# A change to a kernel

A Trainium2 kernel in raw Bass. Each change is traced through the code before it is run; then its result is given, and at the end why.

## The inputs

From the reference program:

~~~python
kernel_name = 'mk_xattn_seq_d4_seqx_r8_3c2079'
~~~

The reference program's inputs, by name, type and shape:

~~~text
x: float32 [8, 128, 256]
ctx_2048: float32 [8, 128, 256]
mask_Bx1xSxS2_ff0: float32 [8, 1, 128, 128]
mask_1x1xSxS2_fc1: float32 [1, 1, 128, 128]
mask_Bx1xSxS2_ff1: float32 [8, 1, 128, 128]
L0_xattn_Wqkv0: float32 [3072, 128]
L0_xattn_Wqkv1: float32 [3072, 128]
L0_xattn_Winj0: float32 [3072, 128]
L0_xattn_Winj1: float32 [3072, 128]
L0_xattn_Wo: float32 [128, 1024]
L0_xattn_bo: float32 [128]
L0_xattn_r_w_bias: float32 [16, 64]
L1_xattn_Wq: float32 [256, 256]
L1_xattn_bq: float32 [256]
L1_xattn_Wk: float32 [256, 64]
L1_xattn_bk: float32 [64]
L1_xattn_Wv: float32 [256, 64]
L1_xattn_bv: float32 [64]
L1_xattn_Wo: float32 [256, 256]
L1_xattn_bo: float32 [256]
L1_xattn_gamma: float32 [256]
L1_xattn_beta: float32 [256]
L2_xattn_ln1_scale: float32 [256]
L2_xattn_ln1_offset: float32 [256]
L2_xattn_wq1: float32 [256, 2048]
L2_xattn_bq1: float32 [2048]
L2_xattn_wk1: float32 [256, 2048]
L2_xattn_bk1: float32 [2048]
L2_xattn_wv1: float32 [256, 2048]
L2_xattn_bv1: float32 [2048]
L2_xattn_wo1: float32 [2048, 256]
L2_xattn_bo1: float32 [256]
L2_xattn_bias_k1: float32 [1, 1, 16, 128]
L2_xattn_bias_v1: float32 [1, 1, 16, 128]
L2_xattn_ln2_scale: float32 [256]
L2_xattn_ln2_offset: float32 [256]
L2_xattn_wq2: float32 [256, 2048]
L2_xattn_bq2: float32 [2048]
L2_xattn_wk2: float32 [256, 2048]
L2_xattn_bk2: float32 [2048]
L2_xattn_wv2: float32 [256, 2048]
L2_xattn_bv2: float32 [2048]
L2_xattn_wo2: float32 [2048, 256]
L2_xattn_bo2: float32 [256]
L2_xattn_bias_k2: float32 [1, 1, 16, 128]
L2_xattn_bias_v2: float32 [1, 1, 16, 128]
L2_xattn_ln_mlp_scale: float32 [256]
L2_xattn_ln_mlp_offset: float32 [256]
L2_xattn_w_fc1: float32 [256, 1024]
L2_xattn_b_fc1: float32 [1024]
L2_xattn_w_fc2: float32 [1024, 256]
L2_xattn_b_fc2: float32 [256]
L3_xattn_ln1_s: float32 [256]
L3_xattn_ln1_b: float32 [256]
L3_xattn_w_qkv: float32 [256, 768]
L3_xattn_b_qkv: float32 [768]
L3_xattn_w_ao: float32 [256, 256]
L3_xattn_b_ao: float32 [256]
L3_xattn_ln2_s: float32 [256]
L3_xattn_ln2_b: float32 [256]
L3_xattn_w_q: float32 [256, 256]
L3_xattn_b_q: float32 [256]
L3_xattn_w_kv: float32 [256, 512]
L3_xattn_b_kv: float32 [512]
L3_xattn_w_co: float32 [256, 256]
L3_xattn_b_co: float32 [256]
L3_xattn_ln3_s: float32 [256]
L3_xattn_ln3_b: float32 [256]
L3_xattn_w1: float32 [256, 1024]
L3_xattn_b1: float32 [1024]
L3_xattn_w2: float32 [1024, 256]
L3_xattn_b2: float32 [256]
~~~

## The kernel

This version passes the check below. Parts that the changes do not touch are left out, as marked.

~~~python
from contextlib import ExitStack
import numpy as np
import concourse.bass as bass
from concourse import mybir
F32 = mybir.dt.float32
F32R = mybir.dt.float32r
ALU = mybir.AluOpType
ACT = mybir.ActivationFunctionType
AX = mybir.AxisListType
P = 128
B = 8
D = 256
# ... lines 13 to 28 left out
class Shared:
    def __init__(self, nc, ctx, ins):
# ... lines 31 to 41 left out
        self.big, self.split = alias([("big", [P, 8192])], 8192, "split_sources", [P, 2, 2, KC, T])
# ... lines 43 to 96 left out
def wait(e, count, value):
    if isinstance(count, Count):
# ... lines 99 to 101 left out
class Ring:
    def __init__(self, kinds, depth):
        self.kinds, self.depth = kinds, depth
    def before(self, n, i):
        m = n - self.depth
        if m < 0:
            if isinstance(i, int) and i == 0:
# ... lines 109 to 114 left out
class Layer0:
    SCALE = 64 ** -0.5
    QK = [(q, half, chunk) for q in range(2) for half in range(2) for chunk in range(2)]
    PACK = 12 * P + 1
    def __init__(self, g):
# ... lines 120 to 159 left out
        flat = [[g.split[:, m, k, :, :].rearrange("p c t -> p (c t)") for k in range(2)] for m in range(2)]
# ... lines 161 to 197 left out
    def pe(self, e):
# ... lines 199 to 205 left out
        def project_qk(p, groups=range(8)):
            if groups[0] == 0:
                e.wait_ge(self.w_lo, 4 * (p + 1))
            for n in groups:
                q, half, chunk = self.QK[n]
                claim(n, p)
                if isinstance(p, int) and p == 0 and n < 3:
                    e.wait_ge(self.src_lo, 4 if n < 2 else 8)
                bs, ls = slice(4 * half, 4 * half + 4), slice(chunk * P, chunk * P + P)
# ... lines 215 to 218 left out
        def project_v(b, p):
            if b >= 2:
                e.wait_ge(self.v_ready, 8 * p + b - 1)
            elif not (isinstance(p, int) and p == 0):
# ... lines 223 to 236 left out
        def transposes(u, jt, p):
            if jt == 0:
# ... lines 239 to 242 left out
                if not (isinstance(p, int) and p == 0 and u == 0):
# ... lines 244 to 251 left out
        def context(u, h, p):
            if h == 0:
# ... lines 254 to 257 left out
                if not (isinstance(p, int) and p == 0 and u == 0):
# ... lines 259 to 264 left out
        def output(u, p, first):
# ... lines 266 to 268 left out
            e.matmul(g.acc[u // 2][:, (u % 2) * D:(u % 2) * D + D], self.wo, g.cx[:, u % 2, :],
                     start=first and u % 2 == 0, stop=True, skip_group_check=True)\
                .then_inc(self.acc_done, 1)
        def steps(slots, p, first):
            for s in slots:
# ... lines 274 to 282 left out
                if 0 <= s - 4 < B:
                    output(s - 4, p, first)
# ... lines 285 to 292 left out
        def pair(p, first):
            for t in range(4):
                steps([B + t], p - 1, first)
# ... lines 296 to 317 left out
    def act(self, e):
        g = self.g
        bank = g.pS
        def high_sources():
            for half in range(2):
                for m, src in enumerate((self.z, self.u)):
                    if half == 0:
                        e.wait_ge((self.z_loaded, self.u_loaded)[m], 16)
                    for b in (4 * half, 4 * half + 2):
# ... lines 327 to 331 left out
        def high_qk(p, groups=range(8)):
            for n in groups:
                q, half, chunk = self.QK[n]
                e.wait_ge(self.s_full, 24 * p + n + 1)
                src = bank[n % 2][:, :].rearrange("p (b l) -> p b l", b=4)
                bs, ls = slice(4 * half, 4 * half + 4), slice(chunk * P, chunk * P + P)
# ... lines 338 to 347 left out
        def exps(u, it, p):
            e.wait_ge(self.nmax, 16 * p + 2 * u + it + 1)
            e.wait_ge(self.s_full, 24 * p + 8 + 2 * u + it + 1)
            if not isinstance(p, int) or p > 0 or u >= 4:
# ... lines 352 to 400 left out
    def dve(self, e):
# ... lines 402 to 422 left out
        def evacuate_c(u, p):
            e.wait_ge(self.c_full, 8 * p + u + 1)
            if not (isinstance(p, int) and p == 0 and u < 2):
# ... lines 426 to 448 left out
        def low_qk(p, groups=range(8)):
            for n in groups:
                q, half, chunk = self.QK[n]
                high = 12 * p + (n if q == 0 else 4 + 2 * (n - 4))
                e.wait_ge(self.qk_hi, high + 1)
                src = bank[n % 2][:, :].rearrange("p (b l) -> p b l", b=4)
                bs, ls = slice(4 * half, 4 * half + 4), slice(chunk * P, chunk * P + P)
# ... lines 456 to 459 left out
                else:
                    for h in range(2):
                        rows = slice(64 * h, 64 * h + 64)
                        if h == 1:
                            e.wait_ge(self.qk_hi, high + 2)
# ... lines 465 to 474 left out
        for half in range(2):
            for m, src in enumerate((self.z, self.u)):
                for b in (4 * half, 4 * half + 2):
# ... lines 478 to 482 left out
                if half == 0:
# ... lines 484 to 532 left out
        def pair(p, more):
            for u in range(B):
                e.wait_ge(self.rec, 16 * p + 2 * u + 1)
                e.tensor_tensor(self.E[:, u % 4, 0, :, :], self.E[:, u % 4, 0, :, :],
                                self.st[:, 3, u % 4, 0, :].unsqueeze(2).broadcast_to([P, 2, D]),
                                ALU.mult).then_inc(self.norm0, 1)
                if more and u >= 4:
                    e.wait_ge(self.w_hi, 2 * p + 3 + (u - 4) // 2)
                    low_weights(u - 4)
        pair(0, True)
        with e.Fori(1, NPAIR - 1) as p:
            pair(p, True)
        pair(NPAIR - 1, False)
GROUPS = B // 2
def row_stats(s, e, k):
    for b in (2 * k, 2 * k + 1):
        wait(e, s.x_ready[0], s.x_ready[1](b))
        e.bn_stats(s.bn[:, b, :], s.g.x[:, b, :]).then_inc(s.stats.sem, 1)
    for b in (2 * k, 2 * k + 1):
        wait(e, s.stats, b + 1)
        e.bn_aggr(s.mv[:, b, :], s.bn[:, b, :]).then_inc(s.aggr.sem, 1)
def row_rstd(s, e, k):
    two = slice(2 * k, 2 * k + 2)
    wait(e, s.aggr, 2 * k + 2)
    e.tensor_scalar(s.ve[:, two], s.mv[:, two, 1], s.eps, None, ALU.add).then_inc(s.veps.sem, 1)
    wait(e, s.veps, k + 1)
    e.tensor_tensor(s.rs[:, two], s.ve[:, two], s.g.eps[:, 1:2].broadcast_to([P, 2]), ALU.pow)\
        .then_inc(s.rstd.sem, 1)
class NormT:
    def __init__(self, g, name, dst, x_ready, prev, norm=None, split=False):
        self.g, self.dst, self.x_ready, self.prev, self.norm = g, dst, x_ready, prev, norm
        self.split = split
        if split:
            (self.hi, self.lo) = g.counts("norm_t_split", high_ready=B, low_ready=B)
        (self.stats, self.aggr, self.veps, self.rstd, self.h, self.t_full, self.done) = g.counts(
            "norm_t" if norm else "plain_t", stats_ready=B, mean_var_ready=B, var_eps_ready=GROUPS,
            rstd_ready=GROUPS, normalised_ready=B, transposed_in_bank=B, transposed_ready=B)
        self.bn = g.st[:, 64:112].rearrange("p (b k) -> p b k", b=B)
        self.mv = g.st[:, 112:128].rearrange("p (b k) -> p b k", b=B)
        self.ve = g.st[:, 128:136]
        self.rs = g.st[:, 136:144]
        self.eps = 1e-5
        self.banks = [g.pT, g.pC]
    def sp(self, e):
        pass
    def dve(self, e):
        if not self.norm:
            return
        for k in range(GROUPS + 1):
            if k < GROUPS:
                row_stats(self, e, k)
            if k >= 1:
                wait(e, self.rstd, k)
                for c in (2 * k - 2, 2 * k - 1):
                    if c >= 4:
                        wait(e, self.t_full, c - 3)
                    e.tensor_scalar(self.g.hn[:, c % 4, :], self.g.x[:, c, :], self.mv[:, c, 0:1],
                                    self.rs[:, c:c + 1], ALU.subtract, ALU.mult)\
                        .then_inc(self.h.sem, 1)
    def pool(self, e):
        if not self.norm:
            return
        for k in range(GROUPS):
            row_rstd(self, e, k)
            if self.split and k >= 2:
                self.low(e, k - 2)
        if self.split:
            self.low(e, GROUPS - 2)
            self.low(e, GROUPS - 1)
    def low(self, e, k):
        for b in (2 * k, 2 * k + 1):
            wait(e, self.hi, b + 1)
            hi, lo = (self.g.split[:, 1, part, :, b * P:b * P + P] for part in range(2))
# ... lines 606 to 615 stand in the diff
                wait(e, self.x_ready[0], self.x_ready[1](b))
            if b >= 2:
                wait(e, self.done, b - 1)
            for c in range(KC):
                src = g.hn[:, b % 4, c * P:c * P + P] if self.norm else g.x[:, b, c * P:c * P + P]
                mm = e.transpose(self.banks[b % 2][:, c * P:c * P + P], src, g.ident)
            mm.then_inc(self.t_full.sem, 1)
    def act(self, e):
        g = self.g
        for b in range(B):
            wait(e, self.t_full, b + 1)
            bank = self.banks[b % 2]
            if self.norm:
                scale, offset = self.norm
                for c in range(KC):
                    i = e.activation(self.dst[:, c, b * P:b * P + P], bank[:, c * P:c * P + P],
                                     ACT.Identity, scale=scale[:, c:c + 1], bias=offset[:, c:c + 1])
            else:
                i = e.activation(self.dst[:, :, b * P:b * P + P],
                                 bank[:, 0:D].rearrange("p (c t) -> p c t", c=KC), ACT.Copy)
            i.then_inc(self.done.sem, 1)
            if self.split and b >= 1:
                self.high(e, b - 1)
        if self.split:
            self.high(e, B - 1)
    def high(self, e, b):
        wait(e, self.done, b + 1)
        ts = slice(b * P, b * P + P)
        e.activation(self.g.split[:, 1, 0, :, ts], self.dst[:, :, ts], ACT.Copy).then_inc(self.hi.sem, 1)
    def read_x(self):
        return (self.h, B) if self.norm else (self.t_full, B)
    def drained(self, batches=B):
        return [(self.done, batches)] + ([(self.lo, batches)] if self.split else [])
class SplitContext:
    def __init__(self, g, free):
        self.g, self.free = g, free
        self.hi, self.lo = g.sem("context_high_ready"), g.sem("context_low_ready")
    def sp(self, e):
        pass
    pe = pool = sp
    def act(self, e):
        g = self.g
        for sem, value in self.free:
            wait(e, sem, value)
        for c in range(KC):
            for half in range(2):
                ts = slice(half * HALF, half * HALF + HALF)
                e.activation(g.split[:, 0, 0, c, ts], g.cT[:, c, ts], ACT.Copy).then_inc(self.hi, 1)
    def dve(self, e):
        g = self.g
        for c in range(KC):
            for half in range(2):
                ts = slice(half * HALF, half * HALF + HALF)
                e.wait_ge(self.hi, 2 * c + half + 1)
                e.tensor_tensor(g.split[:, 0, 1, c, ts], g.cT[:, c, ts],
                                g.split[:, 0, 0, c, ts].bitcast(F32), ALU.subtract).then_inc(self.lo, 1)
    def drained(self):
        return [(self.lo, 4)]
class Project:
    def __init__(self, g, name, prev, w_loaded, q_src, kv_src, wq, wk, wv, bq, bk, bv, groups,
                 keys_ahead=False):
        self.g, self.prev, self.w_loaded, self.keys_ahead = g, prev, w_loaded, keys_ahead
        self.srcs, self.ws, self.bs = (kv_src, q_src), (wk, wq), (bk, bq)
        self.kv_src, self.wv, self.bv, self.groups = kv_src, wv, bv, groups
        (self.full, self.qk, self.vs, self.ones) = g.counts(
            "project", projection_in_bank=16, q_k_ready=8, v_ready=B, v_ones_set=2)
        self.qT = g.qT[:, :].rearrange("p (m t) -> p m t", m=2)
        self.kT = g.kT[:, 0:2 * T].rearrange("p (m t) -> p m t", m=2)
        self.vx = g.big[:, 4096:8192].rearrange("p (b g n) -> p b g n", b=B, g=4)
        self.banks = g.acc
    def sp(self, e):
        pass
# ... lines 688 to 693 stand in the diff
            for m in range(2):
                if n >= 4:
                    wait(e, self.qk, n - 3)
                for c in range(KC):
                    mm = e.matmul(self.banks[n % 4][:, :], self.ws[which][:, c, m * P:m * P + P],
                                  self.srcs[which][:, c, half * HALF:half * HALF + HALF],
                                  start=c == 0, stop=c == KC - 1)
                mm.then_inc(self.full.sem, 1)
                n += 1
    def pe(self, e):
        for sem, value in self.half_prev + self.w_loaded:
            wait(e, sem, value)
        if not self.keys_ahead:
            self.project(e, 0)
        self.project(e, 1)
        width = self.wv.shape[2]
        for b in range(B):
            if b < 4:
                wait(e, self.qk, 5 + b)
            else:
                wait(e, self.vs, b - 3)
            for c in range(KC):
                mm = e.matmul(self.banks[b % 4][:, 0:width], self.kv_src[:, c, b * P:b * P + P],
                              self.wv[:, c, :], start=c == 0, stop=c == KC - 1)
            mm.then_inc(self.full.sem, 1)
    def evacuate(self, e, which):
        n, dst = 4 * which, (self.kT, self.qT)[which]
        for half in range(2):
            for m in range(2):
                wait(e, self.full, n + 1)
                e.activation(dst[:, m, half * HALF:half * HALF + HALF], self.banks[n % 4][:, :],
                             ACT.Identity, bias=self.bs[which][:, m:m + 1]).then_inc(self.qk.sem, 1)
                n += 1
    def act(self, e):
        if not self.keys_ahead:
            self.evacuate(e, 0)
        self.evacuate(e, 1)
    def dve(self, e):
        n = 64 * self.groups
        wait(e, self.ones, 2)
        for b in range(B):
            wait(e, self.full, 8 + b + 1)
            e.tensor_tensor(self.vx[:, b, 0:self.groups, 0:64],
                            self.banks[b % 4][:, 0:n].rearrange("p (g n) -> p g n", g=self.groups),
                            self.bv[:, 0:n].rearrange("p (g n) -> p g n", g=self.groups),
                            ALU.add).then_inc(self.vs.sem, 1)
    def pool(self, e):
        for sem, value in self.prev:
            wait(e, sem, value)
        e.memset(self.vx[:, :, 0:self.groups, 64:65], 1.0).then_inc(self.ones.sem, 1)
        wait(e, self.ones, 1)
        e.memset(self.vx[:, :, 0:self.groups, 65:128], 0.0).then_inc(self.ones.sem, 1)
    def drained(self):
        return [(self.qk, 8), (self.vs, B), (self.ones, 2)]
class SmallHeads:
    def __init__(self, g, name, project, hd, scale, multiply, masks_ready):
        self.g, self.hd, self.scale, self.multiply = g, hd, scale, multiply
        self.keys_ready = [(project.qk, 4)]
        self.q_ready = [(project.qk, 8)]
        self.v_ready = [(project.vs, B), (project.ones, 2)]
        self.masks_ready = masks_ready
        self.one_mask = False
        self.G = (8 if hd == 8 else 4)
        self.per_tile = self.G // 2
        self.heads = g.head8 if hd == 8 else g.head16
        self.N = B * self.G
        (self.keys, self.s_full, self.scaled, self.masked, self.min, self.exp,
         self.t_full, self.pt, self.c_full, self.rec, self.done) = g.counts(
            "small_heads", keys_masked=self.N, scores_in_bank=self.N,
            scores_scaled=self.N, scores_masked=self.N if multiply else 0, min_ready=self.N,
            exp_ready=self.N, transposed_in_bank=self.N, probsT_ready=self.N,
            context_in_bank=self.N, recip_ready=self.N, context_ready=self.N)
        if not multiply:
# ... lines 767 to 862 left out
    def dve(self, e):
# ... lines 864 to 866 left out
        for s in range(self.N + 5):
# ... lines 868 to 884 left out
            if n >= 0:
# ... lines 886 to 892 left out
                step, first = (P, hd * gr) if hd == 8 else (P + hd, 0)
                src = bass.AP(tensor=bank, offset=first, ap=[[512, P], [step, 4], [1, hd]])
# ... lines 895 to 898 left out
    def drained(self):
        return [(self.done, self.N), (self.pt, self.N)]
class OutProject:
# ... lines 902 to 944 left out
            if b >= 2:
                wait(e, self.o_full, b - 1)
            e.activation(g.cx[:, b % 2, :], self.bT[b % 2][:, 0:D], ACT.Copy).then_inc(self.cx.sem, 1)
    def dve(self, e):
        g = self.g
        for b in range(B):
            wait(e, self.xb, b + 1)
            wait(e, self.o_full, b + 1)
            e.tensor_tensor(g.x[:, b, :], self.bO[b % 2][:, 0:D], g.x[:, b, :], ALU.add)\
                .then_inc(self.x.sem, 1)
    def drained(self):
        return [(self.x, B), (self.cx, B)]
class NormRows:
    def __init__(self, g, name, x_ready, eps, gamma, beta):
        self.g, self.x_ready, self.eps, self.gamma, self.beta = g, x_ready, eps, gamma, beta
        (self.stats, self.aggr, self.veps, self.rstd, self.scaled, self.x) = g.counts(
            "norm_rows", stats_ready=B, mean_var_ready=B, var_eps_ready=GROUPS, rstd_ready=GROUPS,
            scaled_ready=B, x_ready=B)
        self.bn = g.st[:, 64:112].rearrange("p (b k) -> p b k", b=B)
        self.mv = g.st[:, 112:128].rearrange("p (b k) -> p b k", b=B)
        self.ve = g.st[:, 128:136]
        self.rs = g.st[:, 136:144]
    def sp(self, e):
        pass
    pe = act = sp
    def dve(self, e):
        g = self.g
        for k in range(GROUPS + 1):
            if k < GROUPS:
                row_stats(self, e, k)
                for b in (2 * k, 2 * k + 1):
                    wait(e, self.aggr, b + 1)
                    e.scalar_tensor_tensor(out=g.x[:, b, :], in0=g.x[:, b, :],
                                           scalar=self.mv[:, b, 0:1], in1=self.gamma,
                                           op0=ALU.subtract, op1=ALU.mult).then_inc(self.scaled.sem, 1)
            if k >= 1:
                wait(e, self.rstd, k)
                for b in (2 * k - 2, 2 * k - 1):
                    wait(e, self.scaled, b + 1)
                    e.scalar_tensor_tensor(out=g.x[:, b, :], in0=g.x[:, b, :],
                                           scalar=self.rs[:, b:b + 1], in1=self.beta,
                                           op0=ALU.mult, op1=ALU.add).then_inc(self.x.sem, 1)
    def pool(self, e):
        for k in range(GROUPS):
            row_rstd(self, e, k)
class Mlp:
    def __init__(self, g, name, prev, func, b1, b2, x_read, ins_names, w_free):
        self.g, self.prev, self.func, self.b1, self.b2, self.x_read = g, prev, func, b1, b2, x_read
        self.ins_names, self.w_free = ins_names, w_free
        (self.w_loaded, self.xb, self.f_full, self.gelu, self.o_full, self.x) = g.counts(
            "mlp", weights_loaded=32, x_plus_bias_ready=B, hidden_in_bank=16,
            gelu_ready=16, output_in_bank=B, x_ready=B)
        self.gT = g.big[:, :].rearrange("p (f t) -> p f t", f=8)
        self.bO = [g.pS[0], g.pS[1], g.pT, g.pC]
    def sp(self, e):
        pass
    def load(self, e):
        g = self.g
        for sem, value in self.w_free:
            wait(e, sem, value)
        e.dma_start(g.w1[:, :, :], g.ins[self.ins_names[0]]).then_inc(self.w_loaded.sem, 16)
        e.dma_start(g.w2[:, :, :], g.ins[self.ins_names[1]]).then_inc(self.w_loaded.sem, 16)
    def pool(self, e):
        wait(e, *self.x_read)
        for b in range(B):
            e.tensor_tensor(self.g.x[:, b, :], self.g.x[:, b, :], self.b2, ALU.add)\
                .then_inc(self.xb.sem, 1)
    def pe(self, e):
        g = self.g
        wait(e, self.w_loaded, 32)
        n = 0
        for half in range(2):
# ... lines 1017 to 1022 stand in the diff
                    mm = e.matmul(g.acc[n % 4][:, :], g.w1[:, c, f * P:f * P + P],
                                  g.hT[:, c, half * HALF:half * HALF + HALF],
                                  start=c == 0, stop=c == KC - 1)
                mm.then_inc(self.f_full.sem, 1)
                n += 1
        for b in range(B):
            wait(e, self.gelu, 8 if b < 4 else 16)
            if b >= 4:
                wait(e, self.x, b - 3)
            for f in range(8):
                mm = e.matmul(self.bO[b % 4][:, 0:D], self.gT[:, f, b * P:b * P + P], g.w2[:, f, :],
                              start=f == 0, stop=f == 7)
            mm.then_inc(self.o_full.sem, 1)
    def act(self, e):
        n = 0
        for half in range(2):
            for f in range(8):
                wait(e, self.f_full, n + 1)
                e.activation(self.gT[:, f, half * HALF:half * HALF + HALF], self.g.acc[n % 4][:, :],
                             self.func, bias=self.b1[:, f:f + 1]).then_inc(self.gelu.sem, 1)
                n += 1
    def dve(self, e):
        g = self.g
        for b in range(B):
            wait(e, self.xb, b + 1)
            wait(e, self.o_full, b + 1)
            e.tensor_tensor(g.x[:, b, :], self.bO[b % 4][:, 0:D], g.x[:, b, :], ALU.add)\
                .then_inc(self.x.sem, 1)
    def drained(self):
        return [(self.x, B), (self.gelu, 16)]
class CrossAttention:
    SCALE = 128 ** -0.5
    PACK = 3 * KC * D + 6
    def __init__(self, g, name, layer, prev, x_read, bo, w_free, wo_free):
        self.g, self.layer, self.prev, self.x_read, self.bo = g, layer, prev, x_read, bo
        self.w_free, self.wo_free = w_free, wo_free
        (self.w_loaded, self.bv_loaded, self.wo_loaded, self.bvx, self.bk, self.xb,
         self.s_full, self.s_free, self.v_full, self.v_ready, self.t_full, self.pt, self.c_full,
         self.ctx, self.acc_done, self.q_bias, self.nmax, self.rec, self.norm, self.x,
         self.w_hi, self.w_lo) = g.counts(
            "cross", pair_weights_loaded=16 * NPAIR, value_rows_loaded=16 * NPAIR,
            wo_loaded=16 * NPAIR, value_bias_ready=NPAIR, learnt_key_ready=2 * NPAIR,
            x_plus_bias_ready=B, s_bank_full=16 * NPAIR, s_bank_free_by_act=16 * NPAIR, values_in_bank=8 * NPAIR,
            values_ready=8 * NPAIR, t_bank_full=8 * NPAIR, probsT_ready=8 * NPAIR,
            c_bank_full=8 * NPAIR, ctx_ready=8 * NPAIR, acc_units_done=8 * NPAIR,
            scaled_q_bias_ready=NPAIR, negmax_ready=8 * NPAIR, recip_ready=8 * NPAIR,
            probs_normalised=8 * NPAIR, x_ready=B, weights_high_ready=2 * NPAIR,
            weights_low_ready=2 * NPAIR)
        self.w = g.wS[:, :, :].rearrange("p k (q c n) -> p k q c n", q=3, c=KC)
        self.bias = g.wA[:, 3 * KC * D:self.PACK]
        self.wo = g.wB[:, 0:2 * D].rearrange("p (h n) -> p h n", h=2)
        self.bias_v = g.wB[:, 2 * D:2 * D + 2]
        self.qT = g.qT[:, :].rearrange("p (h t) -> p h t", h=2)
        self.kT = g.kT[:, :].rearrange("p (h b t) -> p h b t", h=2, b=B)
        self.E = g.E[:, :, 0:2 * (P + 1)].rearrange("p n (h t) -> p n h t", h=2)
        self.PT = g.PT[:, :, 0:D].rearrange("p n (h t) -> p n h t", h=2)
        self.st = g.st[:, 192:224].rearrange("p (k n h) -> p k n h", k=4, n=4)
        self.qb = g.st[:, 224:226]
        self.ring = Ring(["act"] * 16, 2)
    def sp(self, e):
        at = Layer0.at
        w, rows, wo = self.sources()
        with e.Fori(1, NPAIR) as p:
            wait(e, self.v_ready, 8 * p)
            self.load_w(e, at(w, p), rows[bass.ds(p, 1)])
            wait(e, self.acc_done, 8 * p)
            self.load_wo(e, at(wo, p))
    def sources(self):
        return (self.g.ins[f"{k}{self.layer}"] for k in ("l2_w_", "l2_bv_", "l2_wo_"))
    def load_first(self, e):
        w, rows, wo = self.sources()
        for sem, value in self.w_free:
            wait(e, sem, value)
        self.load_w(e, w[0:1].rearrange("a p n -> (a p) n"), rows[0:1])
        for sem, value in self.wo_free:
            wait(e, sem, value)
        self.load_wo(e, wo[0:1].rearrange("a p n -> (a p) n"))
    def load_w(self, e, w, rows):
        g = self.g
        e.dma_start(g.wA[:, 0:self.PACK], w).then_inc(self.w_loaded.sem, 16)
        e.dma_start(g.bv[:, :, :].rearrange("p k n -> p (k n)"), rows.broadcast_to([P, 2 * D]))\
            .then_inc(self.bv_loaded.sem, 16)
    def project(self, e, which, p=0):
        g = self.g
        if which == 0:
# ... lines 1108 to 1113 stand in the diff
            for h in range(2):
                self.claim(e, n, p)
                for i, (c, kw, ks) in enumerate(PARTS):
                    mm = e.matmul(g.pS[n % 2][:, :], self.w[:, kw, 1 - which, c, h * P:h * P + P],
                                  g.split[:, which, ks, c, half * HALF:half * HALF + HALF],
                                  start=i == 0, stop=i == len(PARTS) - 1)
                mm.then_inc(self.s_full.sem, 1)
                n += 1
    def claim(self, e, n, p):
        need = self.ring.before(n, p)
        if need is not None:
            wait(e, self.s_free, need[1])
    def evacuate(self, e, which, p=0):
        n = 4 * which
        for half in range(2):
            for h in range(2):
                wait(e, self.s_full, 16 * p + n + 1)
                bank = self.g.pS[n % 2]
                if which == 0:
                    i = e.activation(self.kT[:, h, 4 * half:4 * half + 4, 0:P],
                                     bank[:, :].rearrange("p (b t) -> p b t", b=4),
                                     ACT.Identity, bias=self.bias[:, 2 + h:3 + h])
                else:
                    if n == 4:
                        wait(e, self.q_bias, p + 1)
                    i = e.activation(self.qT[:, h, half * HALF:half * HALF + HALF], bank[:, :],
                                     ACT.Identity, bias=self.qb[:, h:h + 1], scale=self.SCALE)
                i.then_inc(self.s_free.sem, 1)
                n += 1
    def load_wo(self, e, wo):
        e.dma_start(self.g.wB[:, :], wo).then_inc(self.wo_loaded.sem, 16)
    def pe(self, e):
        g = self.g
        bank = g.pS
        def project_v(b, p):
            if b >= 2:
                wait(e, self.v_ready, 8 * p + b - 1)
            elif not (isinstance(p, int) and p == 0):
                wait(e, (self.pt, self.ctx)[b], 8 * p)
            if b == 0:
                wait(e, self.w_lo, 2 * p + 2)
            for i, (c, kw, ks) in enumerate(PARTS):
                mm = e.matmul((g.pT, g.pC)[b % 2][:, 0:D], g.split[:, 0, ks, c, b * P:b * P + P],
                              self.w[:, kw, 2, c, :], start=i == 0, stop=i == len(PARTS) - 1)
            mm.then_inc(self.v_full.sem, 1)
        def scores(u, p):
            self.claim(e, 8 + u, p)
            if u == 0:
                wait(e, self.s_free, 16 * p + 8)
                wait(e, self.bk, 2 * p + 2)
            for h in range(2):
                mm = e.matmul(bank[u % 2][:, h * (P + 1):(h + 1) * (P + 1)],
                              self.qT[:, h, u * P:u * P + P], self.kT[:, h, u, :],
                              start=True, stop=True)
            mm.then_inc(self.s_full.sem, 1)
        def transposes(u, p):
            wait(e, self.norm, 8 * p + u + 1)
            if u == 0:
                wait(e, self.v_ready, 8 * p + 7)
            if not (isinstance(p, int) and p == 0 and u == 0):
                wait(e, self.pt, 8 * p + u)
            for h in range(2):
                mm = e.transpose(g.pT[:, h * P:h * P + P], self.E[:, u % 4, h, 0:P], g.ident)
            mm.then_inc(self.t_full.sem, 1)
        def context(u, p):
            wait(e, self.pt, 8 * p + u + 1)
            if u == 0:
                wait(e, self.v_ready, 8 * p + 8)
            if not (isinstance(p, int) and p == 0 and u == 0):
                wait(e, self.ctx, 8 * p + u)
            for h in range(2):
                mm = e.matmul(g.pC[:, h * P:h * P + P], g.v[:, u, h * P:h * P + P],
                              self.PT[:, u % 2, h, :], start=True, stop=True)
            mm.then_inc(self.c_full.sem, 1)
        def output(u, p, first):
# ... lines 1189 to 1191 left out
            for h in range(2):
                mm = e.matmul(g.acc[u // 2][:, (u % 2) * D:(u % 2) * D + D],
                              g.cx[:, u % 2, h * P:h * P + P], self.wo[:, h, :],
                              start=first and h == 0 and u % 2 == 0, stop=True,
                              skip_group_check=True)
            mm.then_inc(self.acc_done.sem, 1)
        def steps(slots, p, first):
            for s in slots:
# ... lines 1200 to 1208 left out
                if 0 <= s - 4 < B:
                    output(s - 4, p, first)
# ... lines 1211 to 1214 left out
        def pair(p, first):
            steps(range(B, B + 1), p - 1, first)
            self.project(e, 0, p)
            self.project(e, 1, p)
            steps(range(B + 1, B + 4), p - 1, first)
# ... lines 1220 to 1226 left out
    def act(self, e):
        g = self.g
        bank = g.pS
        def exps(u, p):
            wait(e, self.nmax, 8 * p + u + 1)
            if not isinstance(p, int) or p > 0 or u >= 4:
# ... lines 1233 to 1258 left out
    def dve(self, e):
# ... lines 1260 to 1281 left out
        def evacuate_c(u, p):
# ... lines 1283 to 1285 left out
            if not (isinstance(p, int) and p == 0 and u < 2):
# ... lines 1287 to 1290 left out
        def steps(slots, p, more):
            for s in slots:
# ... lines 1293 to 1302 left out
                if more and s == 5:
                    wait(e, self.w_loaded, 16 * (p + 2))
                    self.high(e, 0, 2 * KC * D)
                if more and s == 6:
                    self.high(e, 2 * KC * D, 3 * KC * D)
# ... lines 1308 to 1334 left out
    def high(self, e, start, end):
        e.tensor_copy(self.g.wS[:, 0, start:end], self.g.wA[:, start:end]).then_inc(self.w_hi.sem, 1)
    def prepare(self, e, p):
# ... lines 1338 to 1345 left out
        if isinstance(p, int) and p == 0:
            self.high(e, 0, qk)
            self.high(e, qk, n)
        wait(e, self.w_hi, 2 * p + 1)
        e.tensor_tensor(g.wS[:, 1, 0:qk], g.wA[:, 0:qk], g.wS[:, 0, 0:qk].bitcast(F32),
                        ALU.subtract).then_inc(self.w_lo.sem, 1)
        if not (isinstance(p, int) and p == 0):
            wait(e, self.s_full, 16 * p)
        wait(e, self.w_hi, 2 * p + 2)
        e.tensor_tensor(g.wS[:, 1, qk:n], g.wA[:, qk:n], g.wS[:, 0, qk:n].bitcast(F32),
                        ALU.subtract).then_inc(self.w_lo.sem, 1)
    def learnt_keys(self, e):
        for h in range(2):
            e.tensor_copy(self.kT[:, h, :, P], self.bias[:, 4 + h:5 + h].broadcast_to([P, B]))\
                .then_inc(self.bk.sem, 1)
    def drained(self):
        return [(self.x, B)]
def store(g, e, ready, base):
    done = g.sem("stored")
    for b in range(B):
        wait(e, ready, base[b])
        e.dma_start(g.out[b], g.x[:, b, :]).then_inc(done, 16)
    e.wait_ge(done, 16 * B)
def build_program(nc, ins, out, stop=None):
    with ExitStack() as ctx:
        g = Shared(nc, ctx, ins)
        g.out = out
        stages, last = plan(g, stop)
        block = ctx.enter_context(nc.Block())
        @block.sync
        def _(e):
            for s in stages:
                s.sp(e)
            store(g, e, *last)
        @block.tensor
        def _(e):
            for s in stages:
                s.pe(e)
        @block.scalar
        def _(e):
            for s in stages:
                s.act(e)
        @block.vector
        def _(e):
            for s in stages:
                s.dve(e)
        @block.gpsimd
        def _(e):
            for s in stages:
                s.pool(e)
class Loads:
    def __init__(self, g, name, loads, free=()):
        self.g, self.loads, self.free = g, loads, free
        self.sem = g.sem(f"{name}_loaded")
    def sp(self, e):
        for sem, value in self.free:
            wait(e, sem, value)
        for dst, src in self.loads:
            e.dma_start(dst, src).then_inc(self.sem, 16)
    def pe(self, e):
        pass
    act = dve = pool = pe
    def done(self):
        return [(self.sem, 16 * len(self.loads))]
class AdditiveMask:
    def __init__(self, g, name, loaded, free):
        self.g, self.loaded, self.free = g, loaded, free
        self.sem = g.sem(f"{name}_amask_ready")
    def pool(self, e):
        for sem, value in self.loaded + self.free:
            wait(e, sem, value)
        e.tensor_scalar(self.g.amask[:, :, :], self.g.mask[:, :, :], -1.0, 10000.0, ALU.add, ALU.mult)\
            .then_inc(self.sem, 1)
    def pe(self, e):
        pass
# ... lines 1421 to 1426 stand in the diff
    w1 = g.w1[:, :, :].rearrange("p c n -> p (c n)")
    l1_loads = Loads(g, "l1", [(w1[:, 0:1792], ins["l1_w"]), (g.mask[:, :, :], ins["mask0"])])
    l0 = Layer0(g)
    stages = [InputLoads(l0), l1_loads, l0]
    x_l0 = (l0.x_done, lambda b: 2 * (b // 2) + 2)
    l0_end = [(l0.f_sd, 4)]
    if stop and stop[0] == "0":
        return stages, (x_l0[0], [x_l0[1](b) for b in range(B)])
    wq, wk = (w1[:, i:i + 512].rearrange("p (c n) -> p c n", c=KC) for i in (0, 512))
    wv = w1[:, 1024:1280].rearrange("p (c n) -> p c n", c=KC)
    wo = w1[:, 1280:1792].rearrange("p (c n) -> p c n", c=KC)
    t1 = NormT(g, "transpose_l1", g.hT, x_l0, l0_end)
    p1 = Project(g, "l1_p", t1.drained(), l1_loads.done(), g.hT, g.cT, wq, wk, wv, col("l1_bq"),
                 col("l1_bk"), row("l1_bv"), 1, keys_ahead=True)
    a1 = SmallHeads(g, "l1_a", p1, 8, 8 ** -0.5, False, l1_loads.done())
    o1 = OutProject(g, "l1_o", a1.drained(), 8, wo, row("l1_bo"), t1.read_x(), [])
    n1 = NormRows(g, "l1_n", by_batch(o1.x), 1e-6, row("l1_gamma"), row("l1_beta"))
    split = SplitContext(g, [(l0.acc_done, 64), (l0.f_x, 4)])
    keys1 = KeysAhead(p1, l1_loads.done() + [(l0.f_xc, 4)])
    t2 = NormT(g, "l2_t1", g.hT, by_batch(n1.x), o1.drained(), (col("l2_ln1_scale"), col("l2_ln1_offset")),
               True)
# ... lines 1448 to 1454 stand in the diff
    masks = Loads(g, "l3_masks", [(g.mask[:, 0, :], ins["mask1"])], a1.drained())
    t3 = NormT(g, "l2_t2", g.hT, by_batch(a2.x), a2.drained(), (col("l2_ln2_scale"), col("l2_ln2_offset")),
               True)
    a3 = CrossAttention(g, "l2_a2", 1, t3.drained(), t3.read_x(), row("l2_bo2"),
                        [(a2.v_ready, 64)], [(a2.acc_done, 64)])
    t4 = NormT(g, "l2_t3", g.hT, by_batch(a3.x), a3.drained(),
               (col("l2_ln_mlp_scale"), col("l2_ln_mlp_offset")))
# ... lines 1462 to 1468 stand in the diff
    wa = g.wA[:, :]
    wc = g.wC[:, :]
    s_loads = Loads(g, "l3_self", [(wa, ins["l3_self"])], [(a3.acc_done, 64)])
    c_loads = Loads(g, "l3_cross", [(wc, ins["l3_cross"])])
    am1 = AdditiveMask(g, "l3_self", masks.done(), [])
    three = lambda w, n: w[:, 0:KC * n].rearrange("p (c n) -> p c n", c=KC)
    wqkv, wao = three(wa, 3 * D), wa[:, 1536:2048].rearrange("p (c n) -> p c n", c=KC)
    wq3, wkv3 = three(wc, D), wc[:, 512:1536].rearrange("p (c n) -> p c n", c=KC)
    wco = wc[:, 1536:2048].rearrange("p (c n) -> p c n", c=KC)
    t5 = NormT(g, "l3_t1", g.hT, by_batch(m2.x), m2.drained(), (col("l3_ln1_s"), col("l3_ln1_b")))
    p5 = Project(g, "l3_p1", t5.drained(), s_loads.done(), g.hT, g.hT, wqkv[:, :, 0:D],
                 wqkv[:, :, D:2 * D], wqkv[:, :, 2 * D:3 * D], col("l3_bq"), col("l3_bk"),
                 row("l3_bv"), 4)
    a5 = SmallHeads(g, "l3_a1", p5, 16, 0.25, True, masks.done() + am1.done())
    a5.one_mask = True
    o5 = OutProject(g, "l3_o1", a5.drained(), 16, wao, row("l3_b_ao"), t5.read_x(), [])
    masks2 = Loads(g, "l3_masks2", [(g.mask[:, :, :], ins["mask2"])], a5.drained())
    am2 = AdditiveMask(g, "l3_cross", masks2.done(), a5.drained())
    t6 = NormT(g, "l3_t2", g.hT, by_batch(o5.x), o5.drained(), (col("l3_ln2_s"), col("l3_ln2_b")))
    p6 = Project(g, "l3_p2", t6.drained(), c_loads.done(), g.hT, g.cT, wq3, wkv3[:, :, 0:D],
                 wkv3[:, :, D:2 * D], col("l3_bq2"), col("l3_bk2"), row("l3_bv2"), 4, keys_ahead=True)
    a6 = SmallHeads(g, "l3_a2", p6, 16, 0.25, True, masks2.done() + am2.done())
    o6 = OutProject(g, "l3_o2", a6.drained(), 16, wco, row("l3_b_co"), t6.read_x(), [])
    t7 = NormT(g, "l3_t3", g.hT, by_batch(o6.x), o6.drained(), (col("l3_ln3_s"), col("l3_ln3_b")))
# ... lines 1493 to 1499 stand in the diff
    return stages, (m3.x, list(range(1, B + 1)))
class InputLoads:
    def __init__(self, stage):
        self.stage = stage
    def sp(self, e):
        self.stage.load_inputs(e)
    def pe(self, e):
        pass
    act = dve = pool = pe
class KeysAhead:
    def __init__(self, stage, prev):
        self.stage, self.prev = stage, prev
    def pe(self, e):
        for sem, value in self.prev:
            wait(e, sem, value)
        self.stage.project(e, 0)
    def act(self, e):
        self.stage.evacuate(e, 0)
    def pool(self, e):
        pass
    dve = sp = pool
class BiasAhead:
    def __init__(self, stage):
        self.stage = stage
    def pool(self, e):
        self.stage.add_bias(e)
    def pe(self, e):
        pass
    act = dve = sp = pe
class FirstPair:
    def __init__(self, stage):
        self.stage = stage
    def sp(self, e):
        self.stage.load_first(e)
    def pool(self, e):
        self.stage.prepare(e, 0)
    def pe(self, e):
        pass
    act = dve = pe
class MlpLoads:
    def __init__(self, mlp):
        self.mlp = mlp
    def sp(self, e):
        self.mlp.load(e)
    def pe(self, e):
        pass
    act = dve = pool = pe
def layout(a):
    f = {k: np.asarray(v) for k, v in a.items()}
    c = np.ascontiguousarray
    out = {}
    out["x_dbl"] = c(f["x"].transpose(1, 0, 2).reshape(P, B * D))
    out["ctx_dbl"] = c(f["ctx_2048"].transpose(1, 0, 2).reshape(P, B * D))
    out["ctxT"] = c(f["ctx_2048"].reshape(T, KC, P).transpose(2, 1, 0))
    w = np.stack([f["L0_xattn_Wqkv0"], f["L0_xattn_Winj0"], f["L0_xattn_Wqkv1"], f["L0_xattn_Winj1"]])
    w = w.reshape(4, 3, NPAIR, P, P).transpose(2, 4, 1, 0, 3).reshape(NPAIR, P, 12 * P)
    rwb = f["L0_xattn_r_w_bias"].reshape(NPAIR, P, 1)
    out["l0_w"] = c(np.concatenate([w, rwb], axis=2))
    out["l0_wo"] = c(f["L0_xattn_Wo"].reshape(P, NPAIR, P).transpose(1, 2, 0))
    tiles = lambda w: w.reshape(-1, P, w.shape[1]).transpose(1, 0, 2)
    flat = lambda w: w.reshape(P, -1)
    wk = np.broadcast_to(f["L1_xattn_Wk"].reshape(D, 8, 1, 8), (D, 8, 4, 8)).reshape(D, D)
    bk = np.broadcast_to(f["L1_xattn_bk"].reshape(8, 1, 8), (8, 4, 8)).reshape(D)
    wv = np.concatenate([f["L1_xattn_Wv"], np.zeros((D, 64), np.float32)], axis=1)
    out["l1_w"] = c(np.concatenate([flat(tiles(f["L1_xattn_Wq"])), flat(tiles(wk)), flat(tiles(wv)),
                                    flat(tiles(f["L1_xattn_Wo"]))], axis=1))
    w, wo, rows = [], [], []
    for i in "12":
        n = lambda name: f[f"L2_xattn_{name}{i}"]
        m = np.stack([n("wq"), n("wk"), n("wv")]).reshape(3, KC, P, NPAIR, D)
        m = m.transpose(3, 2, 0, 1, 4).reshape(NPAIR, P, 3 * KC * D)
        bias = np.stack([n(k).reshape(NPAIR, 2, P) for k in ("bq", "bk", "bias_k")])
# ... lines 1572 to 1612 left out
~~~

## The check

Each version is built for the chip and then run in the instruction-level simulator with its race detector on. The run must end, and the outputs must be finite and agree with the reference within bounds. A version can fail by a data race, a semaphore race, a deadlock, NaN or inf, wrong values, a read of memory that it has not written, or a refusal by the build. The simulator fills memory that was never written with NaN and refuses most reads of bytes that still belong to an earlier tile.

## Change 1, to the kernel above

~~~diff
--- before.py
+++ after.py
@@ -606,10 +606,12 @@
             e.tensor_tensor(lo, self.dst[:, :, b * P:b * P + P], hi.bitcast(F32), ALU.subtract)\
                 .then_inc(self.lo.sem, 1)
     def pe(self, e):
-        g = self.g
         for sem, value in self.prev:
             wait(e, sem, value)
-        for b in range(B):
+        self.transpose(e, range(B // 2))
+    def transpose(self, e, batches):
+        g = self.g
+        for b in batches:
             if self.norm:
                 wait(e, self.h, b + 1)
             else:
@@ -688,6 +690,8 @@
     def project(self, e, which):
         n = 4 * which
         for half in range(2):
+            if half == 1 and which == self.keys_ahead:
+                self.source.transpose(e, range(B // 2, B))
             if half == 1 and not (self.keys_ahead and which == 0):
                 for sem, value in self.prev:
                     wait(e, sem, value)
@@ -1017,6 +1021,8 @@
             for sem, value in (self.half_prev, self.prev)[half]:
                 wait(e, sem, value)
             for f in range(8):
+                if n == 4:
+                    self.source.transpose(e, range(B // 2, B))
                 if n >= 4:
                     wait(e, self.gelu, n - 3)
                 for c in range(KC):
@@ -1108,6 +1114,8 @@
             wait(e, self.w_lo, 2 * p + 1)
         n = 4 * which
         for half in range(2):
+            if which == 1 and half == 1 and isinstance(p, int):
+                self.source.transpose(e, range(B // 2, B))
             if which == 1 and isinstance(p, int):
                 for sem, value in (self.half_prev, self.prev)[half]:
                     wait(e, sem, value)
@@ -1421,6 +1429,8 @@
     act = dve = sp = pe
     def done(self):
         return [(self.sem, 1)]
+def follow(stage, source):
+    stage.source, stage.half_prev = source, source.drained(B // 2)
 def plan(g, stop):
     ins, col, row = g.ins, g.col, g.row
     by_batch = lambda sem: (sem, lambda b: b + 1)
@@ -1448,7 +1458,7 @@
     a2 = CrossAttention(g, "l2_a1", 0, t2.drained() + split.drained(), t2.read_x(), row("l2_bo1"),
                         [(l0.acc_done, 64)], [])
     keys2 = KeysAhead(a2, o1.drained() + [(a1.keys, a1.N)] + split.drained())
-    p1.half_prev = t1.drained(4)
+    follow(p1, t1)
     stages += [keys1, t1, split, FirstPair(a2), p1, BiasAhead(o1), a1, o1, keys2, n1]
     if stop and stop[0] == "1":
         return stages, (n1.x, list(range(1, B + 1)))
@@ -1462,7 +1472,8 @@
     m2 = Mlp(g, "l2_m", t4.drained(), ACT.Gelu, col("l2_b_fc1"), row("l2_b_fc2"), t4.read_x(),
              ("l2_w1", "l2_w2"), o1.drained())
     keys3 = KeysAhead(a3, [(a2.s_free, 16 * NPAIR)])
-    a2.half_prev, a3.half_prev, m2.half_prev = t2.drained(4), t3.drained(4), t4.drained(4)
+    for stage, source in ((a2, t2), (a3, t3), (m2, t4)):
+        follow(stage, source)
     stages += [masks, t2, MlpLoads(m2), a2, FirstPair(a3), keys3, t3, a3, t4, m2]
     if stop and stop[0] == "2":
         return stages, (m2.x, list(range(1, B + 1)))
@@ -1493,7 +1504,8 @@
     m3 = Mlp(g, "l3_m", t7.drained(), ACT.Gelu_apprx_tanh, col("l3_b1"), row("l3_b2"), t7.read_x(),
              ("l3_w1", "l3_w2"), [(m2.x, B)])
     keys6 = KeysAhead(p6, c_loads.done() + a5.drained() + [(a5.keys, a5.N), (o5.cx, B)])
-    p5.half_prev, p6.half_prev, m3.half_prev = t5.drained(4), t6.drained(4), t7.drained(4)
+    for stage, source in ((p5, t5), (p6, t6), (m3, t7)):
+        follow(stage, source)
     stages += [s_loads, c_loads, MlpLoads(m3), am1, t5, p5, BiasAhead(o5), a5, o5, keys6, masks2, am2,
                t6, p6,
                BiasAhead(o6), a6, o6, t7, m3]
~~~

### Trace

1. The hunks in order.
 - `NormT.pe` now issues transposes for batches 0..3 only. A new `transpose(e, batches)` holds the loop (reads `g.hn` or `g.x`, writes `pT`/`pC`, increments `t_full`, waits on `h` and `done`).
 - `Project.project` calls `self.source.transpose` for batches 4..7 before half 1 when `which == self.keys_ahead`.
 - `Mlp.pe` makes the same call at `n == 4`.
 - `CrossAttention.project` makes it for `which == 1 and half == 1 and isinstance(p, int)`.
 - `follow` sets `stage.source` and `stage.half_prev = source.drained(B // 2)`. Three places in `plan` use it for p1; a2, a3, m2; and p5, p6, m3.

2. Names. `follow` is called for p1, a2, a3, m2, p5, p6 and m3 inside `plan`, while the engine methods run later in `build_program`. So `self.source` exists at every call. `drained(4)` gives `(done, 4)`, plus `(lo, 4)` when `split` is set, the same values as the removed lines. This closes.

3. `Project` with `keys_ahead=True` (p1, p6). Is batch 4..7 transposed exactly once? `KeysAhead` calls `project(e, 0)`, and `0 == True` is false. `project(e, 1)` matches once, at half 1. With `keys_ahead=False` (p5) only `which == 0` matches. Once each, so `t_full` ends at 8 per stage.

4. p1 for deadlock. PE issues transposes 0..3, then waits `half_prev`. t1 is built without `split`, so this is `done >= 4` only. ACT in `t1.act` handles b = 0..3: each waits `t_full` b+1, and its activation increments `done`. It then blocks at `t_full >= 5`. `done` is 4, so PE passes. At n = 4 and 5 PE waits `qk` 1 and 2, which `keys1.act` produced earlier on the ACT queue (keys1 stands before t1 in `stages`). PE then transposes 4..7: b=4 needs `done >= 3` and b=7 needs `done >= 6`, both supplied by ACT as it proceeds. The later wait on all of `prev` comes after these transposes. No cycle here. The projections write `acc` and the transposes write `pT`/`pC`, so the banks do not meet.

5. Mlp, m2 and m3. t4 and t7 have no `split`, so half 0 waits `done >= 4` only. At n = 4 the transposes stand before `wait(e, self.gelu, 1)`; gelu 1 comes from ACT after all of `t4.act`, which needs `t_full` 8. Transposes first, then the wait, which is the order that lets ACT reach gelu. n equals 4 once in 16 trips. It holds.

6. CrossAttention a2, whose source t2 has `split=True`. Here `half_prev` is `[(done, 4), (lo, 4)]`. Does `lo >= 4` come about with only batches 0..3 transposed?
 - `lo` is incremented on Pool in `low(e, k)`, which for b = 3 first does `wait(e, self.hi, b + 1)`, that is `hi >= 4`. Its two batches k = 1 are b = 2 and 3.
 - `hi` reaches 4 by `high(e, 3)` on ACT.
 - In `NormT.act` the loop body is `wait(e, self.t_full, b + 1)`, then the activations, then `if self.split and b >= 1: self.high(e, b - 1)`. So `high(e, 3)` is issued in the trip b = 4, behind `wait(e, self.t_full, 5)`.

7. Running it with numbers (counts relative to the stage).
 - ACT, b=0: `t_full` 1, `done` 1, no high.
 - b=1: `t_full` 2, `done` 2, `high(0)`, `hi` 1.
 - b=2: `done` 3, `high(1)`, `hi` 2.
 - b=3: `t_full` 4, `done` 4, `high(2)`, `hi` 3.
 - b=4: `t_full >= 5` is needed, and PE has given 4.
 - Pool: `low(0)` takes `hi` 1 and 2, `lo` 2. `low(1)`: b=2 takes `hi` 3, `lo` 3; b=3 waits `hi >= 4`. It stays there.

8. PE's side of the same moment. `t2.pe` has issued transposes 0..3. The next thing to supply the fifth transpose is `self.source.transpose(e, range(B // 2, B))` in `CrossAttention.project`, guarded by `half == 1`. For p = 0, `which == 1`, half = 0, PE executes `for sem, value in (self.half_prev, self.prev)[half]: wait(e, sem, value)`, so it waits `lo >= 4`, then would issue n = 4 and 5, and only after that enters half 1. PE waits for Pool, Pool for ACT (`hi` 4), ACT for PE (`t_full` 5). The Trainium skill says each engine has its own instruction stream and that engines synchronize only through semaphores; the ScalarE queue is strict FIFO, so `high(3)` cannot go ahead of the blocked b = 4 activation. A cycle on every schedule.

9. Could another increment break the cycle? `t_full` is incremented only in `transpose`, on PE, and `hi` only in `high`, on ACT. The allocation of semaphores by `g.counts` is left out, but any earlier stage's increments would lie below this stage's counts. Before the change PE issued all eight transposes before reaching `half_prev`, so ACT could pass b = 4; the moved batches carried that away. The call that runs pair 0's `project(e, 1)` is in left-out lines of `pe`. However, `KeysAhead` performs only `project(e, 0)` for pair 0, so queries must be projected there with `which == 1` and the integer default p = 0. In step 6's wait list no other entry matters.

10. One remaining place: `pair(p, first)` in `CrossAttention.pe`. Its `first` argument suggests a peeled call with the integer p = 1, whose `project(e, 1, p)` would meet `isinstance(p, int)` again and repeat transposes 4..7 into `pT`/`pC` with waits already met, possibly against pair 0's bank readers. The call lines are left out, so this is only possible, and it stands later than the point where PE stops in pair 0.

11. Weighing. p1 gets through, since t1 has no high/low split. At a2 the PE, ACT and Pool queues wait on each other: `lo` 4 needs `hi` 4, needs `t_full` 5, needs PE past `lo` 4. This is certain on any schedule and precedes the possible bank race of step 10. The forecast is a hang at the first cross attention, with a3 built the same way.

Verdict before the run: it deadlocks (chance of passing: 3 in 100).

### Result

The version deadlocked.

~~~text
DeadlockException: Deadlock detected!
simulate(): machine quiescent with 22 timeline(s) still parked — deadlock:
  core 0 I-11172: parked on SemWait { wait: SyncWait { sync_type: semaphore, id: 172, ant_name: Some("norm_t_split_high_ready"), wait_mode: sem_ge_imm, wait_value: Some(4), wait_reg: None }, receive_overhead_ns: 35 }
  core 0 I-11704: parked on SemWait { wait: SyncWait { sync_type: semaphore, id: 190, ant_name: Some("cross_values_ready"), wait_mode: sem_ge_reg, wait_value: None, wait_reg: Some("SP_tmp_100") }, receive_overhead_ns: 0 }
  core 0 I-2419: parked on SemWait { wait: SyncWait { sync_type: semaphore, id: 173, ant_name: Some("norm_t_split_low_ready"), wait_mode: sem_ge_imm, wait_value: Some(4), wait_reg: None }, receive_overhead_ns: 12 }
  core 0 I-6704: parked on SemWait { wait: SyncWait { sync_type: semaphore, id: 179, ant_name: Some("norm_t_transposed_in_bank"), wait_mode: sem_ge_imm, wait_value: Some(5), wait_reg: None }, receive_overhead_ns: 8 }
[cut]
~~~

## Trying a fix

Steps 6 to 8 found this fault: `norm_t_split_high_ready` stops short of 4, `norm_t_split_low_ready` short of 4 and `norm_t_transposed_in_bank` short of 5. A repair must issue `high(3)` before the wait for the fifth transpose. The repeat that step 10 suspects is likely, so it is closed too.

~~~diff
--- before.py
+++ after.py
@@ -626,4 +626,6 @@
         g = self.g
         for b in range(B):
+            if self.split and b >= 1:
+                self.high(e, b - 1)
             wait(e, self.t_full, b + 1)
             bank = self.banks[b % 2]
@@ -637,6 +639,4 @@
                                  bank[:, 0:D].rearrange("p (c t) -> p c t", c=KC), ACT.Copy)
             i.then_inc(self.done.sem, 1)
-            if self.split and b >= 1:
-                self.high(e, b - 1)
         if self.split:
             self.high(e, B - 1)
@@ -1115,5 +1115,5 @@
         n = 4 * which
         for half in range(2):
-            if which == 1 and half == 1 and isinstance(p, int):
+            if which == 1 and half == 1 and isinstance(p, int) and p == 0:
                 self.source.transpose(e, range(B // 2, B))
             if which == 1 and isinstance(p, int):
~~~

`high(3)` now needs only `done >= 4`, so Pool brings `lo` to 4 and PE reaches the later transposes; `high(7)` still follows the loop. The first write of the split part still follows `t_full` 1, behind PE's wait on `prev`. The `p == 0` guard keeps a peeled pair 1 from transposing again. The remaining risk lies in left-out lines of `CrossAttention` or in another ordering that the hang hid. Chance of passing: 88 in 100.

The patched version passed the check.

The pass confirms the cycle is gone, in the simulator only, since the patched version was not run on a chip. The patch cures it and keeps the moved transposes. The sentence that a repair must issue `high(3)` before the wait for the fifth transpose was too strict: PE could instead issue the transpose of batch 4 before its `half_prev` wait, which would also let ACT reach `high(3)`. It shifts `high` in every split trip where only b = 4 needed it, so activation b now queues behind `high(b - 1)`. The `p == 0` guard rests on a guess at left-out calls, and no run tested it alone.

## Why change 1 failed

The rule is that a wait may be placed ahead of work only if none of its producers needs that work. It follows from the overview page of the Trainium skill, which has engines synchronize only through semaphores. Before the change the same `act` order stood, but PE issued all eight transposes before the `half_prev` wait. A chip would hang too, since the waits are in the program.

The trace in hindsight. The forecast of a hang was right, and steps 6 to 8 decided it. The result settles step 9's doubt whether some other increment could break the cycle: none did. Step 9 inferred pair 0's query projection from left-out lines; the parked wait for `lo` 4 agrees with it. Step 10, the possible repeat of the transposes at an integer p = 1, rested on left-out calls and was not run. The patched version cannot have that repeat, since its condition asks for `p == 0`; whether the failing version would have met it stays open.

To carry over. When work on one queue is moved behind a wait, follow that wait back through every engine to its producers, including a producer that its own queue issues one trip late, behind the wait for the moved work.
